# A change to a kernel

A Trainium2 kernel in raw Bass. Each change is traced through the code before it is run; then its result is given, and at the end why.

## The inputs

From the reference program:

~~~python
kernel_name = 'mk_recurrent_d2_jaxref_r8_dc5f8d'
~~~

The reference program's inputs, by name, type and shape:

~~~text
L0_attn_x: float32 [2, 1024, 128]
L0_attn_WQ: float32 [128, 128]
L0_attn_WK: float32 [128, 128]
L0_attn_WV: float32 [128, 128]
L0_attn_WO: float32 [128, 128]
L0_ffn_gate: float32 [128, 8]
L0_ffn_experts_w1: float32 [8, 128, 512]
L0_ffn_experts_w2: float32 [8, 512, 128]
L0_ffn_experts_w3: float32 [8, 128, 512]
L1_attn_W_omega: float32 [128, 128]
L1_attn_b_omega: float32 [128]
L1_attn_log_scale: float32 [128]
L1_attn_ln_gamma: float32 [512]
L1_attn_ln_beta: float32 [512]
L1_attn_W1: float32 [256, 512]
L1_attn_b1: float32 [256]
L1_attn_W2: float32 [128, 256]
L1_attn_b2: float32 [128]
L1_ffn_router_w: float32 [128, 8]
L1_ffn_w0_kernel: float32 [8, 128, 688]
L1_ffn_w1_kernel: float32 [8, 128, 688]
L1_ffn_wo_kernel: float32 [8, 688, 128]
~~~

## The kernel

This version passes the check below. Parts that the changes do not touch are left out, as marked.

~~~python
from contextlib import ExitStack
import numpy as np
import concourse.bass as bass
from concourse import mybir
ALU = mybir.AluOpType
ACT = mybir.ActivationFunctionType
F32 = mybir.dt.float32
BF16 = mybir.dt.bfloat16
I32 = mybir.dt.int32
I16 = mybir.dt.int16
AX_X = mybir.AxisListType.X
P = 128
B, S, D = 2, 1024, 128
T = B * S
NT = T // P
# ... lines 16 to 18 left out
QT = S // P
E = 8
# ... lines 21 to 55 left out
STAGES = [(half, kt) for half in range(2) for kt in range(QT // 2 * half + QT // 2)]
# ... lines 57 to 61 left out
def max_steps(g, i):
    steps = []
    for j in range(HG):
        for half in range(2 if i >= QT // 2 else 1):
# ... lines 66 to 112 left out
def all_plans():
# ... lines 114 to 127 left out
    half0 = exp_units(QT // 2)
# ... lines 129 to 161 left out
def value_steps(k, r):
# ... lines 163 to 168 left out
    return [("pv", k, r - 3), ("pv", k, r - 2)] + ([("evac", k, 0)] if r - 2 == QT // 2 - 1 else [])
# ... lines 170 to 182 left out
        bank = min(banks, key=lambda i: (used[i], i))
        before, used[bank], held[bank] = held[bank], n, freed
# ... lines 185 to 209 left out
def build(nc, x, WQ, WK, WV, WO, gate, w1, w2, w3, WomT, b_om, log_scale, gamma, beta, W1T, b1, W2T, b2,
# ... lines 211 to 219 left out
    with ExitStack() as ctx:
# ... lines 221 to 234 left out
        xnT = shared[:, :]
# ... lines 236 to 246 left out
        gate_sb = sb("gate_sb", [P, 2, 32])
# ... lines 248 to 264 left out
        MP = region(24832, 2 * QT * 3 * HG // 2, BF16).rearrange("p (s i c) -> p s i c", s=2, i=QT)
# ... lines 266 to 293 left out
        WomT_sb = region(12288, 128)
# ... lines 295 to 316 left out
        banks = ctx.enter_context(nc.psum_tensor("banks", [P, 8, 512], F32))
        psE = banks[:, 0:4, :].rearrange("p (s a) c -> p s (a c)", s=2)
        psM = banks[:, 4:6, :]
        psO = banks[:, 6:8, :].rearrange("p a c -> p (a c)")
        O = banks[:, 7, :]
        turned_in, mixed, mixed_last = banks[:, 4, 0:P], banks[:, 5, 0:D], banks[:, 6, 0:D]
        names = """sum_ps sum_sb ld_const bc_done rows_in half_ready sqrt0_in sqrt0_out ld_spread stacked_done sel_ps sel_a sel_d ld_proj ld_moe0 ld_posr ld_L1 pads_in pads1_in xn_ready xT_ps xT_sb proj_ps
            p1_done rem_done v_ps v_sb ld_gate lg_ps lg_sb selb_ready pre_ps pre_sb routed
            m_ready top_done mp_op m_free e_ready e_free pv_done o_evac mp_ready mrow_ready
            aT_ps aT_sb s_ps rows_ready scattered blkpos_ready a_ps a_sb g_ps u_ps
            sg_done hid_done w1_now w3_now y_ps y_done f_done gated ew_free om_ps om_done
# ... lines 328 to 330 left out
            y1_done disp_ps disp_sb oh_ready dest_in sin_done u1_ps g1_ps hid1_done act1_done gate_zero tail_zero xn1_ready refined full_sb r1_done rem1_done sum_in aT0_sb xT0_sb ld_vecs ld_iota"""
        Z = {n: sem(n) for n in names.split()}
# ... lines 333 to 356 left out
        def _(sp):
            for b in range(B):
                sp.dma_start(x_in[:, QT * b:QT * b + QT, :], x_t[:, QT * b:QT * b + QT, :]).then_inc(ld_x[b], 16)
# ... lines 360 to 373 left out
            sp.dma_start(gate_sb[:, 0, 0:E], gate).then_inc(Z["ld_gate"], 16)
            sp.dma_start(gate_sb[:, 1, 0:E], router).then_inc(Z["ld_gate"], 16)
# ... lines 376 to 464 left out
            sp.dma_start(pscale, bass.AP(pos_rows.tensor, 0, [[0, P], [1, S]])).then_inc(Z["ld_L1"], 16)
            sp.dma_start(rpos, bass.AP(pos_rows.tensor, S, [[0, P], [1, S]])).then_inc(Z["ld_L1"], 16)
            sp.wait_ge(Z["pv_done"], NG * NS)
            sp.dma_start(WomT_sb, WomT).then_inc(Z["ld_L1"], 16)
            sp.dma_start(W1g, W1T.rearrange("(c p) o -> p c o", p=P)).then_inc(Z["ld_L1"], 16)
            sp.dma_start(W2T_sb, W2T.rearrange("(c p) o -> p c o", p=P)).then_inc(Z["ld_L1"], 16)
            sp.dma_start(b2_sb, bass.AP(b2.tensor, 0, [[0, P], [1, D]])).then_inc(Z["ld_L1"], 16)
# ... lines 472 to 500 left out
        def _(pool):
# ... lines 502 to 521 left out
            for n in range(QT, NT):
# ... lines 523 to 594 left out
        def _(act):
            def sqrt_of(times):
                tiles = (slice(QT, NT), slice(0, NT))[times - 1]
                act.wait_ge(Z["sqrt_in"], times)
                act.activation(rstd[:, 1, tiles], rstd[:, 0, tiles], ACT.Sqrt).then_inc(Z["sqrt_out"], 1)
            def sqrt0_of(b):
                act.wait_ge(Z["sqrt0_in"], b + 1)
                act.activation(rstd[:, 1, QT * b:QT * b + QT], rstd[:, 0, QT * b:QT * b + QT], ACT.Sqrt).then_inc(Z["sqrt0_out"], 1)
# ... lines 603 to 608 left out
            def across_copy(c, ps):
                act.wait_ge(Z["xT_ps"], c + 1)
                act.copy(xnT[:, 512 * c:512 * c + 512], ps).then_inc(Z["xT_sb"], 1)
# ... lines 612 to 618 left out
            for c in range(2):
                cols = slice(512 * c, 512 * c + 512)
                for v in (2 * c, 2 * c + 1):
                    part = (parts_q, parts_k)[v % 2]
                    act.wait_ge(Z["proj_ps"], v + 1)
                    act.copy(part[:, 0, cols], psE[:, v % 2, 0:512]).then_inc(Z["p1_done"], 1)
# ... lines 625 to 654 left out
            def silu(c, j):
# ... lines 656 to 658 left out
                act.activation(sg0[:, c % 2, :], psE[:, c % 2, 0:512], ACT.Silu).then_inc(Z["sg_done"], 1)
# ... lines 660 to 679 left out
            def route_exp(b):
                half = rt[:, 1, QT * b:QT * b + QT, :]
                act.wait_ge(Z["gates_d"], 2 + b)
                act.activation(half, half, ACT.Exp).then_inc(Z["gates_exp"], 1)
            def dispatched(g):
                act.wait_ge(Z["disp_ps"], g + 1)
                ps = banks[:, g, :] if g < G1 // 2 else psM[:, g % 2, :]
                act.copy(XT1[:, :, g, :], ps.rearrange("p (e c) -> p e c", e=E)).then_inc(Z["disp_sb"], 1)
# ... lines 688 to 692 left out
            for k in range(-1, NG + 1):
                for step in PLANS[k]:
# ... lines 695 to 715 left out
                    elif step[0] == "evac":
                        _, g, half = step
                        act.wait_ge(Z["pv_done"], NS * g + (NS if half else QT // 2))
# ... lines 719 to 740 left out
            for c in range(2, 4):
                act.wait_ge(Z["xT_ps"], 3 + c)
                act.copy(xnT[:, 512 * c:512 * c + 512], psM[:, c % 2, :]).then_inc(Z["xT_sb"], 1)
# ... lines 744 to 746 left out
            def gelu1(e, k):
# ... lines 748 to 750 left out
                act.activation(act1[HP[k], k % 2, :], psE[0:HS[k][1], k % 2, 0:512],
                               ACT.Gelu_apprx_tanh).then_inc(Z["act1_done"], 1)
            for e in range(E):
                for k in range(HT):
# ... lines 755 to 771 left out
                    elif (e, k) == (7, 1):
                        act.wait_ge(Z["sum_ps"], 1)
                        act.copy(sums[:, 0, :], psO[:, 0:512]).then_inc(Z["sum_sb"], 1)
            act.wait_ge(Z["sum_ps"], 2)
            act.copy(sums[:, 1, :], psO[:, 512:1024]).then_inc(Z["sum_sb"], 1)
            sqrt_of(2)
            for c in range(4):
                act.wait_ge(Z["rb_ps"], c + 1)
                act.copy(cosT[:, 512 * c:512 * c + 512], psO[:, 512 * (c % 2):512 * (c % 2) + 512]).then_inc(Z["rb_sb"], 1)
# ... lines 781 to 789 left out
        def _(dve):
            link = chain(dve, "dve_chain")
            def norm_moments(b):
                for n in range(QT * b, QT * b + QT):
                    ins = dve.bn_stats(stat[:, n, :], x1[:, n, :])
                link(ins)
                for n in range(QT * b, QT * b + QT):
                    ins = dve.bn_aggr(mv[:, n, :], stat[:, n, :])
                link(ins)
                tiles = slice(QT * b, QT * b + QT)
# ... lines 800 to 803 left out
            def norm_rows(b):
                if b == 1:
                    dve.wait_ge(Z["sqrt_out"], 1)
                    refine(slice(QT, NT))
                dve.wait_ge(Z["scattered"], 32 * NT)
                dve.wait_ge(Z["rows_ready"], 16)
                for n in range(QT * b, QT * b + QT):
# ... lines 811 to 845 left out
            R = [rt[:, i, :, :] for i in range(11)]
            r_ = [rs[:, i, :] for i in range(8)]
            tileS = [C[:, C_DUMP:C_DUMP + NT], C[:, C_DUMP + NT:C_DUMP + 2 * NT]]
            dve.memset(gate_sb[:, :, :], 0.0).then_inc(Z["gate_zero"], 1)
# ... lines 850 to 852 left out
            def moments(b):
                tiles = slice(QT * b, QT * b + QT)
                dve.wait_ge(ld_x[b], 16)
                for n in range(QT * b, QT * b + QT):
                    ins = dve.bn_stats(stat[:, n, :], x_in[:, n, :])
                link(ins)
                for n in range(QT * b, QT * b + QT):
# ... lines 860 to 862 left out
            def refined(b):
                dve.wait_ge(Z["sqrt0_out"], b + 1)
                refine(slice(QT * b, QT * b + QT))
            moments(0)
            refined(0)
            for n in range(QT):
# ... lines 869 to 881 left out
            for c in range(2):
                cols = slice(512 * c, 512 * c + 512)
                for v in (2 * c, 2 * c + 1):
# ... lines 885 to 889 left out
                    dve.tensor_tensor(rem[:, v % 2, :], psE[:, v % 2, 0:512], part[:, 0, cols],
# ... lines 891 to 924 left out
            def picked_steps(dst, onehot, t):
                yield begin(dve.tensor_tensor(t, onehot, R[5], ALU.mult))
# ... lines 927 to 929 left out
            def choice0():
                yield from first_max_steps(R[0], r_[0], R[2], R[4], r_[4])
                yield begin(dve.scalar_tensor_tensor(R[1], R[2], -BIG, R[0], ALU.mult, ALU.add))
                after()
                yield from first_max_steps(R[1], r_[1], R[3], R[4], r_[4])
                yield dve.tensor_tensor(sel_b[:, 0, :, :], R[2], R[3], ALU.add).then_inc(Z["selb_ready"], 1)
                yield dve.tensor_tensor(r_[2], r_[1], r_[0], ALU.subtract).then_inc(Z["gates_d"], 1)
            def positions0():
# ... lines 938 to 948 left out
                for half in range(2):
                    for e in range(E // 2 * half, E // 2 * half + E // 2):
                        ins = dve.tensor_tensor_scan(R[7][:, :, e], ones_f[:, 0:NT], R[6][:, :, e], 0.0, ALU.mult, ALU.add)
                    yield begin(ins)
                after()
                yield begin(dve.tensor_tensor(R[5], R[5], R[7], ALU.add))
                after()
                yield begin(dve.tensor_tensor(R[5], R[5], R[6], ALU.subtract))
                after()
                c8 = cmp[:, 0:E * 16].rearrange("p (e k) -> p e k", e=E)
                yield begin(dve.tensor_tensor(c8, R[7][:, NT - 1, :].unsqueeze(2).to_broadcast([P, E, 16]),
# ... lines 960 to 969 left out
                yield begin(dve.tensor_tensor(R[5], R[5], over_tiles(blk_f[:, 2, 0:E]), ALU.add))
                after()
                yield from picked_steps(r_[6], R[2], R[8])
                yield from picked_steps(r_[7], R[3], R[8])
# ... lines 974 to 982 left out
            def hidden(c, j):
# ... lines 984 to 987 left out
                dve.tensor_tensor(hT0[:, c % 2, :], psE[:, c % 2, 512:1024], sg0[:, c % 2, :],
# ... lines 989 to 1038 left out
            def halves(b):
                tiles = slice(QT * b, QT * b + QT)
                return [t[:, tiles, :] for t in R], [t[:, tiles] for t in r_], [t[:, tiles, :] for t in chosen]
            def route_max(b):
                R, r_, chosen = halves(b)
                link(dve.tensor_reduce(r_[0], R[0], AX_X, ALU.max))
                dve.tensor_tensor(R[1], R[0], over_experts(r_[0]), ALU.subtract).then_inc(Z["gates_d"], 1)
                first_equal(R[0], r_[0], chosen[0], R[4], r_[4])
            def route_choice(b):
                R, r_, chosen = halves(b)
                dve.wait_ge(Z["gates_exp"], 2 + b)
                link(dve.scalar_tensor_tensor(R[0], chosen[0], 0.0, R[1], ALU.is_equal, ALU.mult))
                first_max(R[0], r_[1], chosen[1], R[4], r_[4])
                dve.sem_inc(Z["selb_ready"], 1)
                link(dve.scalar_tensor_tensor(R[3], chosen[0], 0.0, chosen[1], ALU.is_equal, ALU.mult))
            def route_weights(b):
                R, r_, _ = halves(b)
                link(dve.tensor_reduce(r_[0], R[1], AX_X, ALU.max))
                link(dve.tensor_reduce(r_[4], R[1], AX_X, ALU.add))
# ... lines 1058 to 1060 left out
            def route_places(b, ps, read):
                R, _, chosen = halves(b)
                first, second, total = (ps[:, 64 * i:64 * i + 64].rearrange("p (n e) -> p n e", e=E) for i in range(3))
                dve.wait_ge(Z["pre_ps"], 2 + b)
                link(dve.tensor_scalar(R[7], total, float(C1), None, ALU.min))
                dve.scalar_tensor_tensor(R[4], first, 1.0, chosen[0], ALU.add, ALU.mult)
                dve.tensor_copy(R[5], first)
                link(dve.tensor_tensor(R[6], second, R[7], ALU.add))
                dve.sem_inc(read, 1)
                link(dve.scalar_tensor_tensor(R[10], R[6], 1.0, R[3], ALU.add, ALU.mult))
                link(dve.tensor_tensor(R[4], R[4], R[10], ALU.add))
            def one_hot(g, dst):
                dve.tensor_tensor(dst.rearrange("p i (e c) -> p i e c", e=E),
                                  iota.unsqueeze(1).unsqueeze(1).to_broadcast([P, 2, E, C1]),
                                  R[4][:, 2 * g:2 * g + 2, :].unsqueeze(3).to_broadcast([P, 2, E, C1]), ALU.is_equal).then_inc(Z["oh_ready"], 1)
# ... lines 1076 to 1081 left out
            for k in range(-1, NG + 1):
                for step in PLANS[k]:
# ... lines 1084 to 1097 left out
                    elif step[0] == "logits":
                        c = step[1]
                        ps = unit_ready()
                        dve.tensor_copy(rt[:, 0, 4 * c:4 * c + 4, :], ps[:, 0:4 * E].rearrange("p (n e) -> p n e", e=E)).then_inc(Z["lg_sb"], 1)
                        dve.wait_ge(Z["lg_sb"], c + 1)
# ... lines 1103 to 1108 left out
                    elif step[0] == "counts":
                        ps = unit_ready()
                        dve.tensor_copy(R[5], ps[:, 0:128].rearrange("p (n e) -> p n e", e=E))
                        dve.tensor_copy(R[6], ps[:, 256:384].rearrange("p (n e) -> p n e", e=E)).then_inc(Z["pre_sb"], 1)
# ... lines 1113 to 1119 left out
                        top, low = (msm[:, i, :].rearrange("p (j i) -> p j i", j=HG)[:, :, tiles] for i in range(2))
                        dve.wait_ge(Z["m_free"], READS_BEFORE[step])
                        if (g, half) != (0, 0):
                            if g > 0:
                                dve.wait_ge(Z["mp_ready"], 2 * g + half - 1)
                            dve.tensor_reduce(top, mpart[:, :, :].rearrange("p (j i) h -> p j i h", j=HG)[:, :, tiles, :], AX_X, ALU.max,
                                              negate=True).then_inc(Z["top_done"], 1)
                            continue
                        link(dve.tensor_reduce(top, mpart[:, :, :].rearrange("p (j i) h -> p j i h", j=HG)[:, :, tiles, :], AX_X, ALU.max))
                        link(dve.tensor_scalar(mp[:, :, :, 0], top, -1.0, None, ALU.mult))
                        link(dve.scalar_tensor_tensor(low, top, -1.0, mp[:, :, :, 0], ALU.mult, ALU.subtract))
                        link(dve.tensor_copy(mp[:, :, :, 1], low))
                        dve.tensor_tensor(mp[:, :, :, 2], low, mp[:, :, :, 1], ALU.subtract).then_inc(Z["mp_ready"], 1)
                    elif step[0] == "maxrow":
                        if step[1:] == (0, 0):
                            dve.tensor_copy(mrow[0:3 * HG, 0, 0:512], unit_ready()[0:3 * HG, :]).then_inc(Z["mrow_ready"], 1)
                        unit += 1
                    elif step[0] == "turn":
                        _, g, half = step
                        b, hq = divmod(g, H // HG)
                        ps = unit_ready().rearrange("p (n j c) -> p n j c", n=4, j=HG)
                        dve.wait_ge(Z["m_free"], FREES[unit][1] - 1)
                        link(dve.reciprocal(rc[:, :, :], ps[:, :, :, DK]))
                        n0 = QT * b + 4 * half
                        dve.tensor_tensor(attn[:, n0:n0 + 4, 32 * hq:32 * hq + 32].rearrange("p n (j d) -> p n j d", j=HG),
                                          ps[:, :, :, 0:DK], rc[:, :, :].unsqueeze(3).to_broadcast([P, 4, HG, DK]),
                                          ALU.mult).then_inc(Z["m_free"], 1)
                        unit += 1
                    elif step[0] == "first_weights":
                        first_weights()
                    elif step[0] == "experts0":
                        experts0()
                    elif step[0] == "last_rows":
                        last_rows()
                    elif step[0] == "combine":
                        combine(ld_y[step[1]], 32, step[1])
                    elif step[0] == "attn_turn":
                        c = step[1]
                        dve.tensor_copy(attnT0[:, 512 * c:512 * c + 512], unit_ready()).then_inc(Z["aT0_sb"], 1)
                        dve.wait_ge(Z["aT0_sb"], c + 1)
                        dve.sem_inc(Z["m_free"], 1)
                        unit += 1
                    elif step[0] == "attn_out":
                        c = step[1]
                        dve.tensor_copy(s_sb[:, 4 * c:4 * c + 4, :], unit_ready().rearrange("p (n d) -> p n d", d=D)).then_inc(Z["m_free"], 1)
                        unit += 1
                    elif step[0] == "finish":
                        if step[1] == 0:
                            dve.wait_ge(Z["m_free"], FREES[unit - 1][1])
                            dve.wait_ge(Z["ld_posr"], 16)
                        link(finish(0, step[1]))
                    elif step[0] == "norm":
                        (norm_moments, norm_rows)[step[1]](0)
                    elif step[0] == "x_turn":
                        c = step[1]
                        dve.tensor_copy(xnT[:, 512 * c:512 * c + 512], unit_ready()).then_inc(Z["xT0_sb"], 1)
                        dve.wait_ge(Z["xT0_sb"], c + 1)
                        dve.sem_inc(Z["m_free"], 1)
                        unit += 1
                    elif step[0] == "logits1":
                        dve.tensor_copy(R[0][:, 0:QT, :], unit_ready()[:, 0:QT * E].rearrange("p (n e) -> p n e", e=E)).then_inc(Z["m_free"], 1)
                        unit += 1
                    elif step[0] == "route_max":
                        dve.wait_ge(Z["m_free"], FREES[unit - 1][1])
                        route_max(0)
                    elif step[0] == "route_choice":
                        route_choice(0)
                    elif step[0] == "route_places":
                        route_places(0, unit_ready(), Z["m_free"])
                        unit += 1
                        dve.wait_ge(Z["ld_iota"], 16)
                        for g in range(G1 // 2):
                            one_hot(g, oh0[:, 2 * g:2 * g + 2, :])
            assert next(choice, None) is None and next(positions, None) is None
            for c in range(2, 4):
                tiles = slice(4 * c, 4 * c + 4)
                dve.wait_ge(Z["gated"], 2)
                dve.wait_ge(Z["s_ps"], c - 1)
                link(dve.tensor_tensor(ya[:, tiles, :], ya[:, tiles, :], psM[:, c % 2, :].rearrange("p (n d) -> p n d", d=D), ALU.mult))
                link(dve.tensor_tensor(x1[:, tiles, :], x1[:, tiles, :], ya[:, tiles, :], ALU.add))
# ... lines 1200 to 1206 stand in the diff
            route_places(1, psM[:, 1, :], Z["pre_sb"])
            for g in range(G1 // 2, G1):
                one_hot(g, oh[:, 2 * g - 8:2 * g - 6, :])
            for b in range(B):
                route_weights(b)
            dve.wait_ge(Z["ld_L1"], 16 * 6)
            dve.wait_ge(Z["el_done"], 1)
            dve.memset(vecs[:, 13:14], HALF_PI)
            link(dve.tensor_scalar(pscale, pscale, vecs[:, 12:13], None, ALU.mult))
            dve.wait_ge(Z["om_ps"], 4)
            for c in range(4):
                dve.scalar_tensor_tensor(tmpA[:, 512 * c:512 * c + 512], psE[:, c // 2, 512 * (c % 2):512 * (c % 2) + 512], vecs[:, 0:1],
                                         pscale[:, 512 * (c % 2):512 * (c % 2) + 512], ALU.add,
                                         ALU.mult).then_inc(Z["om_done"], 1)
            dve.wait_ge(Z["cb_ps"], 1)
            link(dve.tensor_tensor(vecs[:, 14:16], psO[:, 0:2], vecs[:, 10:12], ALU.add))
            for c in range(4):
                ins = dve.tensor_scalar(W1g[:, c, :], W1g[:, c, :], vecs[:, 2 + c:3 + c], None, ALU.mult)
            ins.then_inc(Z["wprep"], 1)
            slots = C[:, C_SLOT:C_SLOT + NT * E].rearrange("p (n e) -> p n e", e=E)
            def slot_of(a):
                picked(r_[2 + a], chosen[a], R[5 + a], R[4])
                link(dve.tensor_tensor(R[10], R[5 + a], slots, ALU.add))
                picked(r_[6 + a], chosen[a], R[10], R[4])
                link(dve.tensor_scalar(r_[5], r_[2 + a], float(C1), None, ALU.is_lt))
                link(dve.tensor_tensor(r_[6 + a], r_[6 + a], r_[5], ALU.mult))
                link(dve.tensor_tensor(rows[a][:, :, W_META], r_[a], r_[5], ALU.mult))
            def destination(a):
                link(dve.tensor_tensor(r_[4], r_[6 + a], r_[2 + a], ALU.subtract))
                link(dve.tensor_scalar(r_[5], r_[6 + a], 0.0, None, ALU.is_gt))
                link(dve.scalar_tensor_tensor(r_[2 + a], r_[2 + a], 32.0, C[:, C_GRP:C_GRP + NT], ALU.mult, ALU.add))
                link(dve.scalar_tensor_tensor(r_[2 + a], r_[4], 1.0 / 16.0, r_[2 + a], ALU.mult, ALU.add))
                link(dve.tensor_tensor(r_[2 + a], r_[2 + a], tileS[a], ALU.subtract))
                link(dve.tensor_tensor(r_[2 + a], r_[2 + a], r_[5], ALU.mult))
                link(dve.tensor_tensor(r_[2 + a], r_[2 + a], tileS[a], ALU.add))
                dve.tensor_copy(posn[:, a, :], r_[2 + a]).then_inc(Z["routed"], 1)
            dve.wait_ge(Z["oh_ready"], G1)
            dve.wait_ge(Z["pre_sb"], 2)
            def summed_half(c, t, b):
                cols = slice(S * b, S * b + S)
                link(dve.tensor_tensor_scan(t[:, cols], ones_f[:, 0:1].to_broadcast([P, S]), ctxT[:, c, cols], 0.0, ALU.mult, ALU.add))
            def averaged(t):
                tv = t.rearrange("p (b t) -> p b t", b=B)
                link(dve.tensor_tensor(tv, tv, rpos.unsqueeze(1).to_broadcast([P, B, S]), ALU.mult))
            def phase_half(b):
                cols = slice(S * b, S * b + S)
                dve.wait_ge(Z["om_done"], 4)
                link(dve.tensor_tensor_scan(tmpB[:, cols], ones_f[:, 0:1].to_broadcast([P, S]), tmpA[:, cols], 0.0, ALU.mult, ALU.add))
            def phase_less(w):
                link(dve.scalar_tensor_tensor(tmpB, tmpA, -w, tmpB, ALU.mult, ALU.add))
            def first_layer_centred():
                dve.wait_ge(Z["wg_ps"], 1)
                for c in range(4):
                    ins = dve.tensor_tensor(W1g[:, c, :], W1g[:, c, :], psO[:, 512:768], ALU.subtract)
                ins.then_inc(Z["wg_done"], 1)
            def recurrence(e, k):
                if (e, k) == (0, 0):
                    slot_of(0)
                elif (e, k) == (1, 0):
                    destination(0)
                elif (e, k) == (2, 1):
                    slot_of(1)
                    destination(1)
                elif (e, k) == (0, 1):
                    phase_half(0)
                elif (e, k) == (0, 3):
                    phase_half(1)
                elif (e, k) == (0, 5):
                    link(dve.tensor_scalar(tmpA, tmpB, 1.0 / TWO_PI, ROUND, ALU.mult, ALU.add))
                    link(dve.tensor_scalar(tmpA, tmpA, ROUND, None, ALU.subtract))
                elif (e, k) == (1, 1):
                    phase_less(CW1)
                    phase_less(CW2)
                elif (e, k) == (1, 3):
                    phase_less(CW3)
                elif (e, k) == (1, 5):
                    dve.tensor_scalar(tmpB, tmpB, PI_DOWN, -PI_DOWN, ALU.min, ALU.max).then_inc(Z["phi_ready"], 1)
                    first_layer_centred()
                elif (e, k) == (2, 3):
                    dve.wait_ge(Z["sin_done"], 1)
                    link(dve.tensor_tensor(ctxT[:, 1, :], xnT, sinT, ALU.mult))
# ... lines 1288 to 1293 left out
                elif (e, k) == (3, 3):
                    dve.wait_ge(Z["trig_done"], 1)
                    link(dve.tensor_tensor(ctxT[:, 0, :], xnT, cosT, ALU.mult))
# ... lines 1297 to 1327 left out
            def context_norm():
                dve.wait_ge(Z["st_ps"], 1)
                for a in range(2):
                    ins = dve.tensor_copy(r_[a].rearrange("p (c n) -> p c n", c=4),
                                          psO[:, 512 * a:512 * a + 512].rearrange("p (n c r) -> p c n r", n=4, c=4)[:, :, :, 0])
# ... lines 1333 to 1339 left out
            def hidden1(s, e, k):
# ... lines 1341 to 1346 left out
                dve.tensor_tensor(hT1[HP[k], s, k, :], psE[HP[k], k % 2, at:at + 512], act1[HP[k], k % 2, :],
# ... lines 1348 to 1359 left out
            def scaled(u):
# ... lines 1361 to 1364 left out
                dve.tensor_tensor(h1g[:, o, cols], psE[:, u % 2, 0:512], cosT[:, cols], ALU.mult).then_inc(Z["h1_pre"], 1)
# ... lines 1366 to 1403 left out
        def _(pe):
# ... lines 1405 to 1413 left out
            def project(v, ps):
                cols = slice(512 * (v // 2), 512 * (v // 2) + 512)
                pe.matmul(ps, wqkv[:, v % 2, :], xnT[:, cols], start=True, stop=True).then_inc(Z["proj_ps"], 1)
            def values(c, ps):
                for n in range(4):
                    ins = pe.matmul(ps[:, P * n:P * n + P], xnT[:, 512 * c + P * n:512 * c + P * n + P], wqkv[:, 2, :],
# ... lines 1420 to 1422 left out
            for c in range(2):
                pe.wait_ge(Z["xT_sb"], c + 1)
                for v in (2 * c, 2 * c + 1):
                    if v >= 2:
                        pe.wait_ge(Z["r_done"], v - 1)
                    project(v, psE[:, v % 2, 0:512])
# ... lines 1429 to 1442 left out
            def places1(b, ps):
                pe.wait_ge(Z["selb_ready"], 2 + b)
                tiles = sel_b[:, :, QT * b:QT * b + QT, :]
# ... lines 1446 to 1483 left out
            def up(c, j, last=False):
                pe.wait_ge(Z["a_sb"], j + 1)
                for w, (gathered, drained, done) in enumerate((("w1_now", "sg_done", "g_ps"), ("w3_now", "hid_done", "u_ps"))):
# ... lines 1487 to 1489 left out
                    for k in range(4):
                        ins = pe.matmul(psE[:, c % 2, 512 * w + P * k:512 * w + P * k + P], w_now[:, c % 2, w, P * k:P * k + P],
# ... lines 1492 to 1529 left out
            for k in range(-1, NG + 1):
                for step in PLANS[k]:
# ... lines 1532 to 1586 left out
                    elif step[0] == "logits":
                        pe.wait_ge(Z["ld_gate"], 32)
                        ps = unit_free()
                        for n in range(4):
                            q = P * (4 * step[1] + n)
                            ins = pe.matmul(ps[:, E * n:E * n + E], xnT[:, q:q + P], gate_sb[:, 0, 0:E], start=True, stop=True)
# ... lines 1593 to 1608 left out
                    elif step[0] == "pv":
                        _, g, stage = step
                        half, kt = STAGES[stage]
                        b, hq = divmod(g, H // HG)
                        q, r = max(P * kt - 512 * half, 0), NS * g + stage
                        pe.wait_ge(Z["e_free"], EXP_UNITS * g + exp_units(stage + 1))
                        if kt == 0 and r > 0:
                            pe.wait_ge(Z["o_evac"], 2 * g + half)
                        elif kt == 0:
                            pe.wait_ge(Z["zero_o"], 1)
                        for j in range(HG):
                            ins = pe.matmul(O[32 * j:32 * j + DK + 1, q:512], V[:, QT * b + kt, HG * hq + j, :],
                                            Pr[:, r % 4, j, 0:512 - q], start=(kt == 0), stop=(kt == 4 * half + 3))
                        ins.then_inc(Z["pv_done"], 1)
                    elif step[0] == "turn":
                        _, g, half = step
                        pe.wait_ge(Z["o_evac"], 2 * g + half + 1)
                        ps = unit_free()
                        for n in range(4):
                            q = P * (4 * half + n)
                            ins = pe.transpose(ps[:, P * n:P * n + P], OT[:, q:q + P], ident)
                        ins.then_inc(Z["m_ready"], 1)
                        unit += 1
                    elif step[0] == "first_weights":
                        pe.wait_ge(Z["ld_moe0"], 48)
                        pe.wait_ge(Z["blkpos_ready"], 1)
                        read_expert(0, 0)
                    elif step[0] == "experts0":
                        name, n = FIRST_TURN
                        pe.wait_ge(Z[name], n)
                        turn_in(0, 0, 1)
                        pe.wait_ge(Z["e_free"], e)
                        pe.wait_ge(Z["m_free"], READS_BEFORE[step])
                        pe.wait_ge(Z["mrow_ready"], sum(name == "mrow_ready" for name, _ in FREES[:unit]))
                        experts0()
                    elif step[0] == "last_rows":
                        down(NB0 - 1, NB0 - 1, mixed_last)
                    elif step[0] == "attn_turn":
                        ps = unit_free()
                        for n in range(4):
                            ins = pe.transpose(ps[:, P * n:P * n + P], attn[:, 4 * step[1] + n, :], ident)
                        ins.then_inc(Z["m_ready"], 1)
                        unit += 1
                    elif step[0] == "attn_out":
                        c = step[1]
                        ps = unit_free()
                        pe.wait_ge(Z["aT0_sb"], c + 1)
                        for n in range(4):
                            q = P * (4 * c + n)
                            ins = pe.matmul(ps[:, P * n:P * n + P], attnT0[:, q:q + P], wo_sb, start=True, stop=True)
                        ins.then_inc(Z["m_ready"], 1)
                        unit += 1
                    elif step[0] == "x_turn":
                        ps = unit_free()
                        pe.wait_ge(Z["xn1_ready"], step[1] + 1)
                        for n in range(4):
                            ins = across(4 * step[1] + n, ps[:, P * n:P * n + P])
                        ins.then_inc(Z["m_ready"], 1)
                        unit += 1
                    elif step[0] == "places1":
                        ps = unit_free()
                        places1(0, ps)
                        pe.wait_ge(Z["pre_ps"], 2)
                        pe.sem_inc(Z["m_ready"], 1)
                        unit += 1
                    elif step[0] == "logits1":
                        ps = unit_free()
                        pe.wait_ge(Z["xT0_sb"], 2)
                        for n in range(QT):
                            ins = pe.matmul(ps[:, E * n:E * n + E], xnT[:, P * n:P * n + P], gate_sb[:, 1, 0:E], start=True, stop=True)
                        ins.then_inc(Z["m_ready"], 1)
                        unit += 1
            pe.wait_ge(Z["m_free"], READS)
            for c in range(2, 4):
                for n in range(4):
                    ins = pe.transpose(psM[:, c % 2, P * n:P * n + P], attn[:, 4 * c + n, :], ident)
                ins.then_inc(Z["aT_ps"], 1)
            for c in range(2, 4):
                pe.wait_ge(Z["aT_sb"], 2)
                for n in range(4):
# ... lines 1689 to 1722 stand in the diff
                elif g >= 6:
                    pe.wait_ge(Z["disp_sb"], g - 1)
                dispatch(g)
            pe.wait_ge(Z["om_done"], 4)
            def up1(s, e, k, uses):
                h0, hn = HS[k]
                if k == 0:
                    pe.wait_ge(w_in[s], 48 * uses)
                if e == 0 and k == 0:
                    pe.wait_ge(Z["disp_sb"], G1)
                if not isinstance(e, int) or HT * e + k >= 2:
                    pe.wait_ge(Z["act1_done"], HT * e + k - 1)
                if k == 1 and e:
                    pe.wait_ge(Z["hid1_done"], HT * e)
                if k == HT - 1:
                    pe.matmul(psE[:, k % 2, 0:512], up_tail[s], XT1[:, e, :, :], start=True, stop=True).then_inc(Z["g1_ps"], 1)
                    return
                pe.matmul(psE[0:hn, k % 2, 0:512], ew[s][0][:, h0:h0 + hn], XT1[:, e, :, :], start=True, stop=True).then_inc(Z["g1_ps"], 1)
                if not isinstance(e, int) or HT * e + k >= 2:
                    pe.wait_ge(Z["hid1_done"], HT * e + k - 1)
                pe.matmul(psE[0:hn, k % 2, 512:1024], ew[s][1][:, TW + h0:TW + h0 + hn], XT1[:, e, :, :], start=True, stop=True).then_inc(Z["u1_ps"], 1)
            def down1(s, e, m):
                if m == 0:
                    pe.wait_ge(wo_in[s], 48 * (e // 2 + 1))
                    pe.wait_ge(Z["hid1_done"], HT * (e + 1))
                    if e >= 2:
                        pe.wait_ge(Z["y1_done"], e - 1)
                    if e == 0:
                        pe.wait_ge(Z["tail_zero"], 1)
                for k in range(HT):
                    ins = pe.matmul(psM[:, e % 2, P * m:P * m + P], hT1[HD[k], s, k, P * m:P * m + P], ew[s][2][HD[k], k, :],
                                    start=(k == 0), stop=(k == HT - 1))
                if m == 3:
                    ins.then_inc(Z["ew_free"], 1)
            def moments(a, src):
                pe.wait_ge(Z["sum_in"], 2 * a + 1)
                for c in range(4):
                    ins = pe.matmul(psO[32 * c:32 * c + 32, 512 * a:512 * a + 512], ones_d[:, 0:32], src[:, 512 * c:512 * c + 512],
                                    start=True, stop=True)
                ins.then_inc(Z["sum_ps"], 1)
            for e in range(E):
                for k in range(HT):
                    up1(e % 2, e, k, e // 2 + 1)
                    if 1 <= k <= 4 and e:
                        down1((e - 1) % 2, e - 1, k - 1)
                    if (e, k) == (1, 1):
                        pe.wait_ge(Z["wprep"], 1)
                        for c in range(4):
                            ins = pe.matmul(psO[:, 512:768], ones_d[:, :], W1g[:, c, :], start=(c == 0), stop=(c == 3))
                        ins.then_inc(Z["wg_ps"], 1)
                if e == E - 2:
                    pe.wait_ge(Z["wg_done"], 1)
                    moments(0, cosT)
            moments(1, tmpA)
            for m in range(4):
                down1(1, E - 1, m)
            for a in range(2):
                pe.wait_ge(Z["sum_sb"], a + 1)
                for n in range(4):
                    ins = pe.transpose(psO[:, 512 * a + P * n:512 * a + P * n + P], sums[:, a, P * n:P * n + P], ident)
            ins.then_inc(Z["st_ps"], 1)
            def spread_scales():
                pe.wait_ge(Z["rb_diag"], 1)
                for c in range(4):
                    if c >= 2:
                        pe.wait_ge(Z["rb_sb"], c - 1)
                    pe.matmul(psO[:, 512 * (c % 2):512 * (c % 2) + 512], ones_f[:, :], sinT[:, 512 * c:512 * c + 512],
                              start=True, stop=True).then_inc(Z["rb_ps"], 1)
            def layer_1(u):
                c, o = divmod(u, 2)
                if u >= 2:
                    pe.wait_ge(Z["h1_pre"], u - 1)
                for f in range(4):
                    ins = pe.matmul(psE[:, u % 2, 0:512], W1g[:, f, P * o:P * o + P], ctxT[:, f, 512 * c:512 * c + 512],
                                    start=(f == 0), stop=(f == 3))
                ins.then_inc(Z["h1_ps"], 1)
            def layer_2(c):
                pe.wait_ge(Z["h1_act"], 2 * c + 2)
                if c >= 2:
                    pe.wait_ge(Z["s1_done"], c - 1)
# ... lines 1803 to 1877 left out
~~~

## The check

Each version is built for the chip and then run in the instruction-level simulator with its race detector on. The run must end, and the outputs must be finite and agree with the reference within bounds. A version can fail by a data race, a semaphore race, a deadlock, NaN or inf, wrong values, a read of memory that it has not written, or a refusal by the build. The simulator fills memory that was never written with NaN and refuses most reads of bytes that still belong to an earlier tile.

## Change 1, to the kernel above

~~~diff
--- before.py
+++ after.py
@@ -1200,7 +1200,7 @@
             norm_moments(1)
             norm_rows(1)
             dve.wait_ge(Z["lg_ps"], 1)
-            dve.tensor_copy(R[0][:, QT:NT, :], psE[:, 0, 0:QT * E].rearrange("p (n e) -> p n e", e=E)).then_inc(Z["lg_sb"], 1)
+            dve.tensor_copy(R[0][:, QT:NT, :], psO[:, 512:512 + QT * E].rearrange("p (n e) -> p n e", e=E)).then_inc(Z["lg_sb"], 1)
             dve.wait_ge(Z["lg_sb"], 5)
             route_max(1)
             route_choice(1)
@@ -1689,34 +1689,33 @@
                     q = P * (4 * c + n)
                     ins = pe.matmul(psM[:, c % 2, P * n:P * n + P], attnT[:, q:q + P], wo_sb, start=True, stop=True)
                 ins.then_inc(Z["s_ps"], 1)
+            def phases(c):
+                pe.matmul(psE[:, c // 2, 512 * (c % 2):512 * (c % 2) + 512], WomT_sb, xnT[:, 512 * c:512 * c + 512],
+                          start=True, stop=True).then_inc(Z["om_ps"], 1)
             for g in range(G1 // 2):
                 dispatch(g)
+            pe.wait_ge(Z["ld_L1"], 16 * 6)
+            for c in range(2):
+                pe.wait_ge(Z["disp_sb"], c + 1)
+                phases(c)
             for c in range(2, 4):
                 pe.wait_ge(Z["xn1_ready"], c + 1)
                 for n in range(4):
                     ins = across(4 * c + n, psM[:, c % 2, P * n:P * n + P])
                 ins.then_inc(Z["xT_ps"], 1)
-            pe.wait_ge(Z["disp_sb"], 3)
             for n in range(QT, NT):
                 if n % 4 == 0:
                     pe.wait_ge(Z["xT_sb"], 3 + n // 4)
-                ins = pe.matmul(psE[:, 0, E * (n - QT):E * (n - QT) + E], xnT[:, P * n:P * n + P], gate_sb[:, 1, 0:E], start=True, stop=True)
+                ins = pe.matmul(psO[:, 512 + E * (n - QT):512 + E * (n - QT) + E], xnT[:, P * n:P * n + P], gate_sb[:, 1, 0:E], start=True, stop=True)
             ins.then_inc(Z["lg_ps"], 1)
-            def phases(c):
-                pe.matmul(psE[:, c // 2, 512 * (c % 2):512 * (c % 2) + 512], WomT_sb, xnT[:, 512 * c:512 * c + 512],
-                          start=True, stop=True).then_inc(Z["om_ps"], 1)
-            pe.wait_ge(Z["ld_L1"], 16 * 6)
-            phases(1)
-            phases(2)
             for o in range(2):
                 for c in range(4):
                     ins = pe.matmul(psO[:, o:o + 1], W1g[:, c, P * o:P * o + P], vecs[:, 6 + c:7 + c], start=(c == 0), stop=(c == 3))
             ins.then_inc(Z["cb_ps"], 1)
             places1(1, psM[:, 1, :])
-            pe.wait_ge(Z["lg_sb"], 5)
-            phases(0)
             pe.wait_ge(Z["disp_sb"], 4)
-            phases(3)
+            for c in range(2, 4):
+                phases(c)
             for g in range(G1 // 2, G1):
                 if g == 5:
                     pe.wait_ge(Z["pre_sb"], 2)
~~~

### Trace

1. The hunks, in order.
   - DVE: the source of the second-half layer-1 router logits moves from `psE[:, 0, 0:QT * E]` (bank 0) to `psO[:, 512:512 + QT * E]` (bank 7). Semaphores `lg_ps` and `lg_sb` keep their counts.
   - PE: `def phases(c)` moves up. After the first dispatches there is now `ld_L1 >= 96`, then `disp_sb >= 1`, `phases(0)`, `disp_sb >= 2`, `phases(1)`, all ahead of the `across` transposes.
   - PE: the wait `disp_sb >= 3` is gone. The logits matmuls write bank 7.
   - PE: the old `phases(1)`, `phases(2)` and the wait `lg_sb >= 5` are gone. After `disp_sb >= 4` come `phases(2)` and `phases(3)`.

2. Bank arithmetic. `psE = banks[:, 0:4, :]` split as `s a` puts `phases(c)` in bank 0, 1, 2, 3 for c = 0, 1, 2, 3. `psM` is banks 4 and 5. `psO` is banks 6 and 7 flattened, so columns 512 to 575 are the first 64 fp32 of bank 7, the bank named `O`. Each logits matmul writes 8 columns: n = 8 writes 512:520, n = 11 writes 536:544, n = 15 writes 568:576. All stay inside one bank. The DVE view is `[128, 64]`, rearranged to `[128, 8, 8]`, matching `R[0][:, 8:16, :]`. VectorE may read PSUM, so the operand is legal.

3. Is bank 7 free when the logits land? Its earlier user is attention: `pv` writes `O`, ACT evacuates it and raises `o_evac`. For each group and half, PE's `turn` has `pe.wait_ge(Z["o_evac"], 2 * g + half + 1)`; for the last group and half 1 that is the complete count. PE passes it inside the plan, before `pe.wait_ge(Z["m_free"], READS)`. Thus every evacuation that `turn` needs has completed before the new write. `mixed_last` and the later `cb_ps` products `psO[:, o:o + 1]` lie in bank 6. The aliasing concern closes at the `turn` wait.

4. Does anything touch bank 7 before DVE has copied it? After `lg_ps`, PE writes `psO[:, 0:2]` in bank 6, so a concurrent DVE read of bank 7 is in a different bank. The Trainium skill's PSUM page says a collision needs the same bank and quadrant. PE's next bank-7 write is `psO[:, 512:768]` at `(e, k) == (1, 1)`, after `wprep >= 1`. DVE raises `wprep` after its own `dve.wait_ge(Z["lg_sb"], 5)`, which follows completion of the copy. Closed.

5. Flags in bank 7. Every logits matmul has `start=True, stop=True` and disjoint columns. By the PSUM page the start clears bits, not data, and no logits group remains open, so earlier columns keep their values. The attention accumulations in that bank are finished by step 3. The later `wg` group begins with `start=(c == 0)`. No stale addition.

6. `phases(0)` and `phases(1)`: are destination and inputs ready? `dispatch(0..3)` puts tiles in banks 0 to 3, and ACT's `dispatched(g)` reads `banks[:, g, :]` and raises `disp_sb`. `phases(0)` follows `disp_sb >= 1`, `phases(1)` follows `disp_sb >= 2`. ACT may still be reading bank 2 or 3 while PE writes 0 or 1; different banks. The moving operand is `xnT` columns 0:512 and 512:1024, written by DVE in `x_turn`; PE's `logits1` has `pe.wait_ge(Z["xT0_sb"], 2)` earlier in its queue. `WomT_sb` is the third of the six `ld_L1` transfers, and `16 * 6` is waited before. The full sum of six transfers of 16 is needed for 96, so no partial completion can meet it. Reads closed.

7. `phases(2)` and `phases(3)`: banks 2 and 3 need `disp_sb >= 3` and `>= 4`; the printed wait is 4. Columns 1024:2048 of `xnT` come from ACT; the logits loop waited `xT_sb >= 5` at n = 8 and `>= 6` at n = 12. That covers both column blocks. `om_ps` still receives four increments, all from PE, before DVE's `wait_ge(Z["om_ps"], 4)`.

8. Could the new early `disp_sb` waits deadlock? PE now withholds `xT_ps` 5 and 6 until `disp_sb` is 2. If ACT placed `dispatched(0)` after its `xT_ps >= 3 + c` copies, both would wait for ever. The ACT calls are in left-out lines 719 to 740 or 744 to 746, so the question is which the surrounding lines allow.

9. In the passing version PE waits `disp_sb >= 3` before raising `lg_ps`. DVE's `route_max(1)`, and with it `gates_d` 3, follows `lg_ps`. ACT's `route_exp(1)` waits `gates_d >= 3`. Hence `dispatched(0..2)` must precede `route_exp(1)` on ACT, or the original would hang. This alone still permits a place between the xT copies and `route_exp(1)`.

10. After the copies only three lines exist, 744 to 746, before `def gelu1`. `route_exp(1)` must follow the xT copies because its logits need them. `dispatched(4..7)` must also follow, since PE issues those dispatches after `places1(1, ...)`. A call plus a two-line loop fills those lines. With `route_exp(1)` ahead of a simple loop, the loop can begin at 3 or 4, not lower, by step 9; then calls 0 to 2 lie in 719 to 740, ahead of the copies. The layout is inferred rather than printed, but it makes `disp_sb >= 2` reachable. `disp_sb >= 4` stays after `places1`, so a fourth copy following `route_exp(1)` is also served.

11. Could the earlier `ld_L1 >= 96` close a cycle? The printed SP waits on the way are `pv_done >= NG * NS`, satisfied by PE's plan before this point. Meanwhile DVE can go through `norm_rows(1)` without the new transposes; it stops only at `lg_ps`. SP lines 376 to 464 are left out; an unusual wait there would matter, but the printed lines show none that needs `xT_ps` 5 or `lg_ps`.

12. Removed `lg_sb >= 5`: it protected bank 0 from `phases(0)` overwriting the logits. The logits are now in bank 7. For later PE work, `places1(1, ...)` still waits `selb_ready >= 3`, raised by `route_choice(1)`, which follows DVE's `lg_sb` wait. Removed `disp_sb >= 3`: its targets were banks 0, 1 and 2, now guarded by 1, 2 and 4. Nothing else printed loses cover.

13. The following users of `psM` and `psE`. `across` writes banks 4 and 5 after `xn1_ready` 3 and 4, which DVE raises after consuming the `s_ps` tiles, as before. `places1` writes bank 5 after `xT_sb >= 6`. `dispatch(4)` starts in bank 4 after the same wait. `up1` overwrites `psE` only after `om_done >= 4`. No neighbour moved out of its guard.

14. Weighing: the riskiest new access is the logits write into bank 7, closed by the `o_evac` wait in the last `turn`. The remaining risk is a cycle through ACT's unseen order or SP's unseen waits; step 10's count argues against the first. The forecast is that the version passes.

Verdict before the run: it passes the check (chance of passing: 89 in 100).

### Result

The version passed the check.

## Why change 1 passed

A near version failed with a data race:

~~~text
PsumBankConflict: PSUM bank conflict (core 0): DVE READ(banks) and the earlier PE WRITE(banks) both use PSUM bank 6, partitions 0-31, and nothing orders them: the earlier instruction is PE instruction #2205 and engine DVE is only synchronized with PE instructions through #2197.
Prior Instruction I-7999 :  PE Matmult out=[dt.float32@banks_set+3073:[[4096, 128], [1, 1]]] in=[dt.float32@vecs_set+9:[[16, 128], [1, 1]], dt.float32@arena_set+13312:[[42752, 128], [1, 128]]] start_tensor_calc=False stop_tensor_calc=True tile_size=(128, 128) tile_position=(0, 0)  update:S[cb_ps]++1
[cut]
~~~

From that version to this one:

~~~diff
--- before.py
+++ after.py
@@ -1201,5 +1201,5 @@
             norm_rows(1)
             dve.wait_ge(Z["lg_ps"], 1)
-            dve.tensor_copy(R[0][:, QT:NT, :], psO[:, P:P + QT * E].rearrange("p (n e) -> p n e", e=E)).then_inc(Z["lg_sb"], 1)
+            dve.tensor_copy(R[0][:, QT:NT, :], psO[:, 512:512 + QT * E].rearrange("p (n e) -> p n e", e=E)).then_inc(Z["lg_sb"], 1)
             dve.wait_ge(Z["lg_sb"], 5)
             route_max(1)
@@ -1707,5 +1707,5 @@
                 if n % 4 == 0:
                     pe.wait_ge(Z["xT_sb"], 3 + n // 4)
-                ins = pe.matmul(psO[:, P + E * (n - QT):P + E * (n - QT) + E], xnT[:, P * n:P * n + P], gate_sb[:, 1, 0:E], start=True, stop=True)
+                ins = pe.matmul(psO[:, 512 + E * (n - QT):512 + E * (n - QT) + E], xnT[:, P * n:P * n + P], gate_sb[:, 1, 0:E], start=True, stop=True)
             ins.then_inc(Z["lg_ps"], 1)
             for o in range(2):
~~~

The easiest place to break was the new home of the logits. PE raises `lg_ps` and goes straight on to `psO[:, o:o + 1]`, the `cb_ps` products, with no wait in between, while DVE may still be copying the logits out.

In the near version the copy read `psO[:, P:P + QT * E]`, columns 128 to 191 of `psO`, which is bank 6. The products write columns 0 and 1 of bank 6. The message names that pair: the DVE read and a PE Matmult at `banks_set+3073` (3073 = 6 × 512 + 1) updating `cb_ps`, on bank 6, partitions 0-31. The bytes are disjoint; the bank and quadrant are shared.

Here `psO[:, 512:512 + QT * E]` puts the copy in bank 7. PE's next printed write there, `psO[:, 512:768]`, waits for `wprep`, which DVE raises after `dve.wait_ge(Z["lg_sb"], 5)`. The rule is in the message and on the skill's PSUM page: two engines must be ordered per bank and quadrant, not per address.

Earlier users of bank 7 are finished by PE's `o_evac` wait in `turn`. The early `phases(0)` and `phases(1)` are held by `disp_sb` 1 and 2.

On a chip. No chip run of this version is shown, and a pass in the simulator leaves that open.

The trace in hindsight. Step 4 decided it: it set the `cb_ps` write in bank 6 against the copy in bank 7, the separation that the near version lacked. Steps 3 and 6 close the other new accesses from printed lines. Steps 8 to 10 rested on a guess about ACT lines that are left out, and step 11 on left-out SP lines; the pass settles both, since the run ended without deadlock. Step 14 ranked the earlier evacuation of bank 7 as the riskiest point, whereas the near version failed at the neighbour in step 4.

To carry over. When a matmul result moves to another PSUM bank, list what PE writes next in that bank and quadrant before the reader's completion is awaited, even at disjoint columns; a free column range in a shared bank is not enough.
